# A change to a kernel

A Trainium2 kernel in raw Bass. Each change is traced through the code before it is run; then its result is given, and at the end why.

## The inputs

From the reference program:

~~~python
kernel_name = 'mk_macaron_d1_jaxref_r8_1f7a91'
~~~

The reference program's inputs, by name, type and shape:

~~~text
L0_attn_x: float32 [1, 2048, 128]
L0_attn_in_proj_w: float32 [128, 288]
L0_attn_conv_w: float32 [4, 1, 288]
L0_attn_conv_b: float32 [288]
L0_attn_theta: float32 [1, 1, 32, 4, 4]
L0_attn_decay_slopes: float32 [28]
L0_attn_anchor_slopes: float32 [4]
L0_attn_score_scale: float32 [32]
L0_attn_deriv_logits: float32 [3]
L0_attn_norm_scale: float32 [32]
L0_attn_W_re: float32 [16, 4]
L0_attn_W_im: float32 [16, 4]
L0_attn_out_proj_w: float32 [128, 128]
L0_ffn_gate_w: float32 [8, 128]
L0_ffn_gate_b: float32 [8]
L0_ffn_w1: float32 [8, 512, 128]
L0_ffn_b1: float32 [8, 512]
L0_ffn_w2: float32 [8, 128, 512]
L0_ffn_b2: float32 [8, 128]
~~~

## The kernel

This version passes the check below. Parts that the changes do not touch are left out, as marked.

~~~python
from contextlib import ExitStack
import numpy as np
import concourse.bass as bass
from concourse import mybir
F32 = mybir.dt.float32
BF16 = mybir.dt.bfloat16
I32 = mybir.dt.int32
ALU = mybir.AluOpType
ACT = mybir.ActivationFunctionType
AX = mybir.AxisListType
P = 128
L = 2048
D = 128
NT = L // P
GT = 4
NG = NT // GT
CH = GT * P
E = 8
HID = 512
HC = HID // P
NBLK = NT + E - 1
RING = 6
LEAD = 3
TURNS = (NBLK - LEAD) // RING
TAIL = LEAD + TURNS * RING
K = 32
H = D // K
M = 4
A = 4
CK = 4
PAD = CK - 1
TOTAL = 2 * D + K
EPS = 1e-5
ROUND = 12582912.0
ROUND_POS = 8388608.0
TWO_PI = float(np.nextafter(np.float32(2 * np.pi), np.float32(0)))
RSQRT_SEED = float(0x5F3759DF)
S_DIV = 1.0 / (2.0 * H * M)
class Steps:
    def __init__(self, engine, semaphore):
        self.engine, self.semaphore, self.count = engine, semaphore, 0
    def did(self, instruction):
        self.count += 1
        instruction.then_inc(self.semaphore, 1)
    def wait(self):
        self.engine.wait_ge(self.semaphore, self.count)
    def then(self, instruction):
        self.did(instruction)
        self.wait()
def build(nc, x, gate_w, gate_b, w1, b1, w2, b2, in_w, conv_w, conv_b, theta, score_par, deriv,
          norm_scale, w_reim, out_w, out):
    with ExitStack() as ctx:
        def sb(name, shape, dt=F32):
            return ctx.enter_context(nc.sbuf_tensor(name, shape, dt))
        def pb(name, shape=(P, 512), dt=F32):
            return ctx.enter_context(nc.psum_tensor(name, list(shape), dt))
        def sem(name):
            return ctx.enter_context(nc.semaphore(name))
        pairs = nc.dram_tensor("pairs", (L, 2 * D), F32, kind="Internal").ap()
        x1_rows = nc.dram_tensor("x1_rows", (L, D), F32, kind="Internal").ap()
# ... lines 61 to 73 left out
        dmix = sb("dmix", [P, 8])
        ns_sb = sb("ns_sb", [P, 2, M])
        wri_sb = sb("wri_sb", [P, 2, M, H])
        wbd_sb = sb("wbd_sb", [P, 2 * M, K, H])
        ow_sb = sb("ow_sb", [P, D])
        ident = sb("ident", [P, P])
        head_mask = sb("head_mask", [P, K])
        before = sb("before", [P, P], BF16)
        ones_b = sb("ones_b", [P, P], BF16)
        first_tile = sb("first_tile", [P, E, NT])
        rev_e = sb("rev_e", [P, E])
        ones_e = sb("ones_e", [P, E])
        blk_no = sb("blk_no", [P, NBLK])
        tok_no = sb("tok_no", [P, 1])
        tile_no = sb("tile_no", [P, NT])
        slot_no = sb("slot_no", [P, P], BF16)
        no_tok = sb("no_tok", [P, NBLK])
        half_pi = sb("half_pi", [P, 1])
        round_c = sb("round_c", [P, 1])
        expand = sb("expand", [P, P])
        tw = sb("tw", [P, CH])
        anchor = sb("anchor", [P, 4])
        head_i = sb("head_i", [P, 1], I32)
        xr = sb("xr", [P, NT, D])
        xn = sb("xn", [P, NT, D])
        rows = sb("rows", [P, RING, 2, D])
        res = sb("res", [P, NBLK, D])
        st = sb("st", [P, NT, 6])
        ln = sb("ln", [P, 8, NT])
        lg = sb("lg", [P, E, NT])
        oh = sb("oh", [P, E, NT], BF16)
        rt = sb("rt", [P, 2, E, NT])
        re8 = sb("re8", [P, 4, E])
        mx = sb("mx", [P, NT])
        slot_b = sb("slot_b", [P, 2, NT])
        inv = sb("inv", [P, 2, NBLK])
        tok_i = sb("tok_i", [P, NBLK], I32)
        cmp_b = sb("cmp_b", [1, NBLK, E])
        exp_f = sb("exp_f", [1, NBLK])
        exp_i = sb("exp_i", [1, NBLK], I32)
        xT = sb("xT", [P, PAD + L])
        xsT = sb("xsT", [P, 2, P])
        w1_now = sb("w1_now", [P, 2, HID])
        hT = sb("hT", [P, 2, HID])
        zs = sb("zs", [P, PAD + CH])
        sx = sb("sx", [P, CH])
        pw = sx
        val = sb("val", [P, 2, CH])
        gate = sb("gate", [P, NG, CH])
        in_blk = val[:, :, :].rearrange("p i n -> p (i n)").bitcast(BF16)[:, 0:NT * 3 * NBLK].rearrange(
            "p (n i b) -> p n i b", i=3, b=NBLK)
        ub = sb("ub", [P, M, CH])
# ... lines 126 to 128 left out
        pos = hT[:, 0, :]
        ga, g_sb = w1_now[:, 0, :], w1_now[:, 1, :]
        dmx = sb("dmx", [P, 2, CH])
        ygt = hT[:, 1, :]
        imb = sb("imb", [P, M, CH])
        num = sb("num", [P, 2 * M + 1, CH])
        carry = sb("carry", [P, 2 * M + 1, 1])
        sq = sb("sq", [P, 2 * M + 1, CH])
        nw = sb("nw", [P, 3, P + GT])
        rs = rows[:, 0:2, :, :].rearrange("p r i (k h) -> p (r i) k h", h=H)
        ln1 = sb("ln1", [P, 5])
        p_t = pb("p_t")
        p_m = pb("p_m")
        p_a = pb("p_a")
        p_b = pb("p_b")
        p_c = pb("p_c")
        p_d = pb("p_d")
        p_y = pb("p_y")
        p_x = pb("p_x")
        in_slot = w1_now[:, :, :].rearrange("p i n -> p (i n)").bitcast(BF16).rearrange("p (n s) -> p n s", s=P)
        INV = p_c[:, 0:2 * NBLK].rearrange("p (i b) -> p i b", b=NBLK)
        p_h = (p_a, p_b)
        p_xs, p_ys = (p_x, p_t), (p_y, p_m)
        p_hd = (p_y, p_x)
        p_turned = lambda q: (p_t, p_d, p_c, p_b)[q % NG] if q < 2 * NG else p_t
        LOG = p_m[:, 0:P].rearrange("p (n e) -> p n e", e=E)
        RANK = p_m[:, P:2 * P].rearrange("p (e n) -> p e n", e=E)
        TOT = p_m[:, 2 * P:3 * P].rearrange("p (e n) -> p e n", e=E)
        SQS = p_m[:, 3 * P:4 * P]
        s_x = [sem(f"s_x{g}") for g in range(NG)]
        s_small = sem("s_small")
        s_w1 = sem("s_w1")
        s_w2 = sem("s_w2")
        s_b = sem("s_b")
        s_pairs = sem("s_pairs")
        s_x1 = [sem(f"s_x1{g}") for g in range(NG)]
        s_rows = [sem(f"s_rows{i}") for i in range(RING)]
        s_scat = sem("s_scat")
        const_ready = sem("const_ready")
        pos_ready = sem("pos_ready")
        wz_ready = sem("wz_ready")
# ... lines 170 to 178 left out
        lg_done = sem("lg_done")
        oh_ready = sem("oh_ready")
        rank_done = sem("rank_done")
        slot_ready = sem("slot_ready")
        in_blk_ready = sem("in_blk_ready")
        in_slot_ready = sem("in_slot_ready")
        inv_done = sem("inv_done")
        tok_ready = sem("tok_ready")
# ... lines 187 to 207 left out
        val_ready = sem("val_ready")
# ... lines 209 to 225 left out
        sq_done = sem("sq_done")
# ... lines 227 to 230 left out
        dve_step = sem("dve_step")
        pool_step = sem("pool_step")
        act_step = sem("act_step")
        N_SMALL = 12 * 16
        def xn_waits(engine, q, n):
            if q >= 2 * NG:
                engine.wait_ge(xn_ready, 2 * 2 * NG + GT * (q - 2 * NG) + n + 1)
            else:
                engine.wait_ge(xn_ready, 2 * q + min(n + 1, 2))
                if n >= 2:
                    engine.wait_ge(xna_ready, 2 * q + n - 1)
        block = ctx.enter_context(nc.Block())
        @block.sync
        def _(sp):
            x_v = x.rearrange("(n p) d -> p n d", p=P)
            x1_v = x1_rows.rearrange("(n p) d -> p n d", p=P)
            for g in range(NG):
                sp.dma_start(xr[:, GT * g:GT * (g + 1), :], x_v[:, GT * g:GT * (g + 1), :]).then_inc(s_x[g], 16)
            for dst, src in ((gw_sb[:, :], gate_w), (gb_sb[:, :], gate_b.broadcast_to([P, E])),
                             (inw_sb[:, :], in_w),
# ... lines 251 to 261 left out
            def store_pairs(f):
                for g in range(NG):
                    t = slice(GT * g, GT * (g + 1))
                    if f == 0:
                        sp.wait_ge(s_x[g], 16)
                        xn_waits(sp, g, GT - 1)
                    else:
                        sp.wait_ge(x_ready, g + 1)
                        xn_waits(sp, 2 * NG + g, GT - 1)
                    sp.dma_start(pairs_v[:, t, 0, :], xn[:, t, :]).then_inc(s_pairs, 16)
                    sp.dma_start(pairs_v[:, t, 1, :], xr[:, t, :]).then_inc(s_pairs, 16)
# ... lines 273 to 280 left out
        def _(pool):
            steps = Steps(pool, pool_step)
            g_ = nc.gpsimd
            steps.did(g_.memset(ident[:, :], 0.0))
            steps.did(g_.memset(half_pi[:, :], float(np.pi / 2)))
            steps.did(g_.memset(round_c[:, :], ROUND))
            steps.did(g_.memset(head_mask[:, :], 1.0))
            steps.did(g_.memset(before[:, :], 1.0))
            steps.did(g_.memset(ones_b[:, :], 1.0))
            steps.did(g_.memset(first_tile[:, :, :], 1.0))
            steps.did(g_.memset(ones_e[:, :], 1.0))
            steps.did(g_.memset(carry[:, :, :], 0.0))
            steps.did(g_.memset(xT[:, 0:PAD], 0.0))
            steps.did(g_.iota(rev_e[:, :], pattern=[[-1, E]], base=E, channel_multiplier=0, allow_small_or_imprecise_dtypes=True))
            steps.did(g_.iota(blk_no[:, :], pattern=[[1, NBLK]], base=0, channel_multiplier=0, allow_small_or_imprecise_dtypes=True))
            steps.did(g_.iota(tok_no[:, :], pattern=[[0, 1]], base=0, channel_multiplier=1, allow_small_or_imprecise_dtypes=True))
            steps.did(g_.iota(tile_no[:, :], pattern=[[1, NT]], base=1, channel_multiplier=0, allow_small_or_imprecise_dtypes=True))
            steps.did(g_.iota(slot_no[:, :], pattern=[[1, P]], base=0, channel_multiplier=0, allow_small_or_imprecise_dtypes=True))
            steps.did(g_.iota(no_tok[:, :], pattern=[[P, NBLK]], base=L + P, channel_multiplier=1, allow_small_or_imprecise_dtypes=True))
            steps.did(g_.memset(rows[:, :, :, :], 0.0))
            steps.did(g_.iota(head_i[:, :], pattern=[[0, 1]], base=0, channel_multiplier=1))
            steps.did(g_.memset(expand[:, :], 1.0))
            steps.wait()
            steps.did(g_.affine_select(out=ident[:, :], in_=ident[:, :], compare_op=ALU.not_equal, fill=1.0, base=0,
                                       pattern=[[-1, P]], channel_multiplier=1))
            steps.did(g_.affine_select(out=before[:, :], in_=before[:, :], compare_op=ALU.is_ge, fill=0.0, base=-1,
                                       pattern=[[1, P]], channel_multiplier=-1))
            steps.did(g_.memset(first_tile[:, :, 0:1], 0.0))
            steps.then(g_.affine_select(out=head_mask[:, :], in_=head_mask[:, :], compare_op=ALU.is_ge, fill=0.0, base=0,
                                        pattern=[[-H, K]], channel_multiplier=1))
            g_.affine_select(out=head_mask[:, :], in_=head_mask[:, :], compare_op=ALU.is_ge, fill=0.0, base=H - 1,
                             pattern=[[H, K]], channel_multiplier=-1).then_inc(const_ready, 1)
            pool.wait_ge(const_ready, 1)
            for c in range(NG):
                g_.iota(pos[K * c:K * (c + 1), :], pattern=[[1, CH]], base=CH * c, channel_multiplier=0, allow_small_or_imprecise_dtypes=True).then_inc(pos_ready, 1)
                pool.wait_ge(pos_ready, c + 1)
            for c in range(NG):
# ... lines 318 to 321 left out
            g_.tensor_tensor(cw_sb[:, :, :], cw_sb[:, :, :],
                             inw_sb[:, 0:2 * D].rearrange("p (a n) -> p a n", a=1).broadcast_to([P, CK, 2 * D]),
                             ALU.mult).then_inc(wz_ready, 1)
            g_.tensor_scalar(th_sb[:, :], th_sb[:, :], float(1 / (2 * np.pi)), 0.0, ALU.mult, ALU.add).then_inc(th_ready, 1)
            steps.then(g_.tensor_tensor(wri_sb[:, :, :, :], wri_sb[:, :, :, :],
                                        ns_sb[:, :, :].rearrange("p r (m a) -> p r m a", a=1).broadcast_to([P, 2, M, H]), ALU.mult))
# ... lines 328 to 332 left out
            def token_blocks(f):
                pool.wait_ge(slot_ready, f + 1)
                col = lambda ap: ap.rearrange("p (n a) -> p n a", a=1).broadcast_to([P, NT, NBLK])
                g_.tensor_tensor(in_blk[:, :, 0, :], in_blk[:, :, 2, :], col(tile_no[:, :]), ALU.mult).then_inc(in_blk_ready, 1)
                g_.tensor_scalar(in_blk[:, :, 1, :], in_blk[:, :, 2, :], tok_no[:, 0:1], 0.0, ALU.mult, ALU.add).then_inc(in_blk_ready, 1)
            def blocks(f):
                b0 = NBLK * f
                dst = (x1_rows, out)[f]
                def gather(b):
                    g_.indirect_dma_start(out=rows[:, b % RING, :, :].rearrange("p i d -> p (i d)"), out_offset=None, in_=pairs[:, :],
                                          in_offset=bass.IndirectOffsetOnAxis(ap=tok_i[:, b:b + 1], axis=0),
                                          bounds_check=L - 1, oob_is_err=False).then_inc(s_rows[b % RING], 16)
                def scatter(b):
                    pool.wait_ge(yb_ready, b + b0 + 1)
                    g_.indirect_dma_start(out=dst[:, :], out_offset=bass.IndirectOffsetOnAxis(ap=tok_i[:, b:b + 1], axis=0),
                                          in_=res[:, b, :], in_offset=None,
                                          bounds_check=L - 1, oob_is_err=False).then_inc(s_scat, 16)
                pool.wait_ge(tok_ready, f + 1)
                pool.wait_ge(s_pairs, 16 * 2 * NG * (f + 1))
                for b in range(RING):
                    gather(b)
                for b in range(NBLK):
                    scatter(b)
                    if b + RING < NBLK:
                        gather(b + RING)
            def phases(c):
                x_c = val[:, c % 2, :]
                pool.wait_ge(val_ready, c + 1)
                if c >= 1:
                    pool.wait_ge(r_ready, c)
# ... lines 363 to 371 left out
            def imag(c):
                pool.wait_ge(g_ready, c + 1)
                pool.wait_ge(sin_ready, c + 1)
                if c >= 1:
                    pool.wait_ge(im_sums, M * c)
                g_.tensor_tensor(imb[:, :, :], sn[:, :, :],
                                 g_sb.rearrange("p (a n) -> p a n", a=1).broadcast_to([P, M, CH]), ALU.mult).then_inc(im_ready, 1)
            def add_squares(c):
                pool.wait_ge(sq_ready, 3 * (c + 1))
                steps.then(g_.tensor_tensor(sq[:, 0:4, :], sq[:, 0:4, :], sq[:, 4:8, :], ALU.add))
                steps.then(g_.tensor_tensor(sq[:, 0:2, :], sq[:, 0:2, :], sq[:, 2:4, :], ALU.add))
                g_.tensor_tensor(sq[:, 0, :], sq[:, 0, :], sq[:, 1, :], ALU.add).then_inc(sqs_ready, 1)
# ... lines 384 to 402 left out
        def _(act):
            steps = Steps(act, act_step)
            def normalise(f):
                act.wait_ge(rstd_ready, f + 1)
                if f:
                    act.wait_ge(xt_done, NG)
                    act.wait_ge(s_pairs, 16 * 2 * NG)
                for g in range(NG):
                    for n in range(GT * g + 2, GT * (g + 1)):
                        nc.scalar.activation(xn[:, n, :], xr[:, n, :], ACT.Identity, scale=ln[:, 6, n:n + 1],
                                             bias=ln[:, 3, n:n + 1]).then_inc(xna_ready, 1)
            def to_free(q):
                g = q % NG
                act.wait_ge(xt_done, q + 1)
                nc.scalar.copy(xT[:, PAD + CH * g:PAD + CH * (g + 1)], p_turned(q)[:, :]).then_inc(xT_ready, 1)
# ... lines 418 to 428 left out
            def blocks(f):
                b0 = NBLK * f
                def copy_x(b, r):
                    act.wait_ge(tx_done, b + b0 + 1)
                    if isinstance(b, int) and r + b0 >= 2:
                        act.wait_ge(h_done, b + b0 - 1)
                    nc.scalar.copy(xsT[:, r % 2, :], p_xs[r % 2][:, 0:P]).then_inc(xsT_ready, 1)
                def copy_w1(b, r):
                    e = act.value_load(exp_i[0:1, bass.ds(b, 1)], min_val=0, max_val=E - 1)
                    if isinstance(b, int) and r + b0 >= 2:
                        act.wait_ge(h_done, b + b0 - 1)
                    nc.scalar.copy(w1_now[:, r % 2, :], w1_sb[:, bass.ds(e, 1), :].rearrange("p a h -> p (a h)")).then_inc(w1_ready, 1)
                act.wait_ge(tok_ready, f + 1)
                if f == 0:
                    act.wait_ge(s_w1, 16)
                copy_w1(0, 0)
                copy_x(0, 0)
                copy_w1(1, 1)
                copy_x(1, 1)
                for b in range(LEAD):
                    copy_x(b + 2, b + 2)
                    copy_w1(b + 2, b + 2)
                with act.Fori(0, TURNS) as t:
                    for r in range(LEAD, LEAD + RING):
                        copy_x(t * RING + (r + 2), r + 2)
                        copy_w1(t * RING + (r + 2), r + 2)
            def values(c):
                act.wait_ge(zv_done, c + 1)
                if c >= 2:
                    act.wait_ge(poly_ready, c - 1)
                nc.scalar.activation(val[:, c % 2, :], p_a[:, :], ACT.Identity, bias=cbv_sb[:, 0:1]).then_inc(val_ready, 1)
            def score_copy():
                act.wait_ge(s_done, 1)
                nc.scalar.copy(zs[:, 0:PAD], p_y[:, 0:PAD]).then_inc(zs_ready, 1)
                nc.scalar.copy(zs[:, PAD:PAD + CH], p_x[:, :]).then_inc(zs_ready, 1)
            def score_exp():
                act.wait_ge(sx_ready, 1)
                nc.scalar.activation(sx[:, :], sx[:, :], ACT.Exp).then_inc(ex_ready, 1)
            def gates(c):
                act.wait_ge(zg_done, c + 1)
                nc.scalar.activation(gate[:, c, :], p_b[:, :], ACT.Silu, bias=cbv_sb[:, 1:2]).then_inc(gate_ready, 1)
            def round_phase(c):
                act.wait_ge(u_ready, M * (c + 1))
                if c >= 1:
                    act.wait_ge(sin_ready, c)
                nc.scalar.activation(vb[:, :, :], ub[:, :, :], ACT.Identity, bias=round_c[:, :]).then_inc(v_ready, 1)
            def trig(c):
                act.wait_ge(r_ready, c + 1)
                if c >= 2:
                    act.wait_ge(re_sums, M * (c - 1))
                nc.scalar.activation(cs[:, c % 2, :, :], vb[:, :, :], ACT.Abs).then_inc(abs_ready, 1)
                if c >= 1:
                    act.wait_ge(im_ready, c)
                nc.scalar.activation(sn[:, :, :], vb[:, :, :], ACT.Sin, scale=-TWO_PI).then_inc(sin_ready, 1)
                act.wait_ge(abs_ready, c + 1)
                nc.scalar.activation(cs[:, c % 2, :, :], cs[:, c % 2, :, :], ACT.Sin, scale=-TWO_PI, bias=half_pi[:, :]).then_inc(cos_ready, 1)
            def squares(c):
                if c >= 1:
                    act.wait_ge(sq_done, c)
                act.wait_ge(re_sums, M * (c + 1))
                nc.scalar.activation(sq[:, 0:M, :], num[:, 0:M, :], ACT.Square).then_inc(sq_ready, 1)
                act.wait_ge(dmx_ready, c + 1)
                nc.scalar.activation(sq[:, 2 * M, :], dmx[:, c % 2, :], ACT.Square, scale=float(np.sqrt(EPS / S_DIV / H))).then_inc(sq_ready, 1)
                act.wait_ge(im_sums, M * (c + 1))
                nc.scalar.activation(sq[:, M:2 * M, :], num[:, M:2 * M, :], ACT.Square).then_inc(sq_ready, 1)
            blocks(0)
            normalise(1)
            to_free(NG)
            to_free(NG + 1)
            to_free(NG + 2)
            to_free(NG + 3)
            values(0)
            score_copy()
            round_phase(0)
            score_exp()
            values(1)
            gates(0)
            trig(0)
            round_phase(1)
            values(2)
            gates(1)
            for c in range(NG + 2):
                if c + 1 < NG:
                    trig(c + 1)
                if c < NG:
                    squares(c)
                if c + 2 < NG:
                    round_phase(c + 2)
                    gates(c + 2)
                if c + 3 < NG:
                    values(c + 3)
                if c >= 2:
                    to_free(2 * NG + c - 2)
            blocks(1)
        @block.tensor
        def _(pe):
            mm = nc.tensor.matmul
            pe.wait_ge(const_ready, 1)
            def turn(q):
                if q > 2 * NG:
                    pe.wait_ge(xT_ready, q)
                for n in range(GT):
                    xn_waits(pe, q, n)
                    last = nc.tensor.transpose(p_turned(q)[:, P * n:P * (n + 1)], xn[:, GT * (q % NG) + n, :], ident[:, :])
                last.then_inc(xt_done, 1)
            def logits(q):
                g = q % NG
                pe.wait_ge(xT_ready, q + 1)
                if q >= 2 * NG:
                    pe.wait_ge(tok_ready, 1)
                for n in range(GT * g, GT * (g + 1)):
                    last = mm(LOG[:, n, :], xT[:, PAD + P * n:PAD + P * (n + 1)], gw_sb[:, :], start=True, stop=True)
                last.then_inc(lg_done, 1)
            def ranks(f):
                pe.wait_ge(oh_ready, f + 1)
                oh_v = oh[:, :, :].rearrange("p e n -> p (e n)")
                mm(p_m[:, P:2 * P], before[:, :], oh_v, start=True, stop=True)
                mm(p_m[:, 2 * P:3 * P], ones_b[:, :], oh_v, start=True, stop=True).then_inc(rank_done, 1)
            def slot_tokens(f):
                pe.wait_ge(in_blk_ready, 2 * (f + 1))
                for n in range(NT):
                    if n % GT == 0:
                        pe.wait_ge(in_slot_ready, NG * f + n // GT + 1)
                    last = mm(p_c[:, 0:2 * NBLK], in_slot[:, n, :], in_blk[:, n, 0:2, :].rearrange("p i b -> p (i b)"),
                              start=(n == 0), stop=(n == NT - 1))
                last.then_inc(inv_done, 1)
            def blocks(f):
                b0 = NBLK * f
                def turn_x(b, r, t=0):
                    gathers = f * ((NBLK - r % RING + RING - 1) // RING) + r // RING + 1
                    pe.wait_ge(s_rows[r % RING], t * 16 + 16 * gathers)
                    nc.tensor.transpose(p_xs[r % 2][:, 0:P], rows[:, r % RING, 0, :], ident[:, :]).then_inc(tx_done, 1)
                def expert(b):
                    return pe.value_load(exp_i[0:1, bass.ds(b, 1)], min_val=0, max_val=E - 1)
                def hidden(b, r):
                    pe.wait_ge(xsT_ready, b + b0 + 1)
                    pe.wait_ge(w1_ready, b + b0 + 1)
                    for j in range(HC):
                        last = mm(p_h[r % 2][:, P * j:P * (j + 1)], w1_now[:, r % 2, P * j:P * (j + 1)], xsT[:, r % 2, :], start=True, stop=True)
                    last.then_inc(h_done, 1)
                def expert_out(b, r, e):
                    pe.wait_ge(hT_ready, b + b0 + 1)
                    if r + b0 >= 2:
                        pe.wait_ge(yb_ready, b + b0 - 1)
                    for j in range(HC):
                        last = mm(p_ys[r % 2][:, 0:P], hT[:, r % 2, P * j:P * (j + 1)],
                                  w2_sb[:, bass.ds(e, 1), j, :].rearrange("p a d -> p (a d)"),
                                  start=(j == 0), stop=(j == HC - 1))
                    last.then_inc(y_done, 1)
                pe.wait_ge(ids_ready, f + 1)
                turn_x(0, 0)
                turn_x(1, 1)
                hidden(0, 0)
                pe.wait_ge(s_w2, 16)
                for b in range(LEAD):
                    e = expert(b)
                    turn_x(b + 2, b + 2)
                    hidden(b + 1, b + 1)
                    expert_out(b, b, e)
                with pe.Fori(0, TURNS) as t:
                    for r in range(LEAD, LEAD + RING):
                        e = expert(t * RING + r)
                        turn_x(t * RING + (r + 2), r + 2, t)
                        hidden(t * RING + (r + 1), r + 1)
                        expert_out(t * RING + r, r, e)
                for b in range(TAIL, NBLK):
                    if b + 1 < NBLK:
                        hidden(b + 1, b + 1)
                    expert_out(b, b, expert(b))
            def scores():
                for c in range(NG):
                    mm(p_x[K * c:K * (c + 1), :], inw_sb[:, 2 * D:TOTAL], xT[:, PAD + CH * c:PAD + CH * (c + 1)], start=True, stop=True)
                    last = mm(p_y[K * c:K * (c + 1), 0:PAD], inw_sb[:, 2 * D:TOTAL], xT[:, CH * c:CH * c + PAD], start=True, stop=True)
                last.then_inc(s_done, 1)
            def project_values(c):
                if c >= 1:
                    pe.wait_ge(val_ready, c)
                for j in range(CK):
                    last = mm(p_a[:, :], cw_sb[:, j, 0:D], xT[:, CH * c + j:CH * c + j + CH], start=(j == 0), stop=(j == CK - 1))
                last.then_inc(zv_done, 1)
            def project_gates(c):
                if c >= 1:
                    pe.wait_ge(gate_ready, c)
                for j in range(CK):
                    last = mm(p_b[:, :], cw_sb[:, j, D:2 * D], xT[:, CH * c + j:CH * c + j + CH], start=(j == 0), stop=(j == CK - 1))
                last.then_inc(zg_done, 1)
            def spread(dst, src):
                return nc.tensor.transpose(dst, src.rearrange("p k h -> p (k h)"), ident[:, :])
            def weights(c):
                pe.wait_ge(pw_ready, 1)
                if c >= 1:
                    pe.wait_ge(pwp_used, c)
                rows_c = slice(K * c, K * (c + 1))
                mm(p_c[:, :], expand[rows_c, :], pw[rows_c, :], start=True, stop=True).then_inc(pwp_done, 1)
            def square_sums(c):
                pe.wait_ge(sqs_ready, c + 1)
                if c >= 1:
                    pe.wait_ge(rs_ready, c)
                for n in range(GT):
                    for i in (0, 2 * M):
                        last = mm(SQS[:, K * n:K * (n + 1)], sq[:, i, P * n:P * (n + 1)], head_mask[:, :],
                                  start=(i == 0), stop=(i == 2 * M))
                last.then_inc(sq_done, 1)
            def heads(c):
                if c >= 2:
                    pe.wait_ge(yt_ready, c - 1)
                else:
                    pe.wait_ge(zs_ready, 2)
                for i in range(2 * M):
                    if i == 0:
                        pe.wait_ge(re_sums, M * (c + 1))
                    if i == M:
                        pe.wait_ge(im_sums, M * (c + 1))
                    last = mm(p_hd[c % 2][:, :], wbd_sb[:, i, :, :].rearrange("p k h -> p (k h)"), num[:, i, :],
                              start=(i == 0), stop=(i == 2 * M - 1))
                last.then_inc(w_done, 1)
            def spread_rs(c):
                pe.wait_ge(rs_ready, c + 1)
                if c >= 1:
                    pe.wait_ge(x_ready, c)
                for n in range(GT):
                    last = spread(p_d[:, P * n:P * (n + 1)], rs[:, n, :, :])
                last.then_inc(rsp_done, 1)
            def outputs(c):
                pe.wait_ge(yt_ready, c + 1)
                for n in range(GT):
                    last = mm(p_d[:, P * n:P * (n + 1)], ygt[:, P * n:P * (n + 1)], ow_sb[:, :], start=True, stop=True)
                last.then_inc(o_done, 1)
            pe.wait_ge(s_small, N_SMALL)
            turn(0)
# ... lines 659 to 670 left out
            pe.wait_ge(xT_ready, NG + 2)
            project_values(0)
            pe.wait_ge(xT_ready, 2 * NG)
            scores()
            project_values(1)
            project_gates(0)
            weights(0)
            project_gates(1)
            weights(1)
            project_values(2)
            for c in range(NG + 2):
                if 1 <= c <= NG:
                    square_sums(c - 1)
                if c < NG:
                    heads(c)
                if c + 2 < NG:
                    weights(c + 2)
                    project_gates(c + 2)
                if 1 <= c <= NG:
                    spread_rs(c - 1)
                if c + 3 < NG:
                    project_values(c + 3)
                if c >= 2:
                    turn(2 * NG + c - 2)
                if 1 <= c <= NG:
                    outputs(c - 1)
                if c >= 2:
                    logits(2 * NG + c - 2)
            ranks(1)
            slot_tokens(1)
            blocks(1)
        @block.vector
        def _(dve):
            steps = Steps(dve, dve_step)
            v = nc.vector
            ts, tt, stt = v.tensor_scalar, v.tensor_tensor, v.scalar_tensor_tensor
            def over(ap, n):
                return ap.rearrange("p (a m) -> p a m", a=1).broadcast_to([ap.shape[0], n, ap.shape[1]])
            def each(ap, n):
                return ap.rearrange("p (m a) -> p m a", a=1).broadcast_to([ap.shape[0], ap.shape[1], n])
            def rsqrt(y, a, t):
                steps.then(ts(y.bitcast(I32), a.bitcast(I32), -0.5, RSQRT_SEED, ALU.mult, ALU.add))
                for _ in range(3):
                    steps.then(stt(t, y, -0.5, y, ALU.mult, ALU.mult))
                    steps.then(tt(t, t, a, ALU.mult))
                    steps.then(stt(y, t, 1.5, y, ALU.add, ALU.mult))
            def moments(n0, nt, var, loads=None):
                tiles = slice(0, nt)
                for n in range(nt):
                    if loads and n % GT == 0:
                        dve.wait_ge(loads[(n0 + n) // GT], 16)
                    steps.did(v.bn_stats(st[:, n, :], xr[:, n0 + n, :]))
                steps.wait()
                steps.did(tt(ln[:, 0, tiles], st[:, tiles, 1], st[:, tiles, 4], ALU.subtract))
                steps.did(tt(ln[:, 1, tiles], st[:, tiles, 1], st[:, tiles, 4], ALU.add))
# ... lines 726 to 730 left out
            def normalise(q, n0, rstd, ahead=0):
                tiles = range(2) if q < 2 * NG else range(GT)
                for n in tiles:
                    ts(xn[:, n0 + n, :], xr[:, n0 + n, :], ln[:, 4, ahead + n:ahead + n + 1], rstd[:, ahead + n:ahead + n + 1],
                       ALU.subtract, ALU.mult).then_inc(xn_ready, 1)
            def norm(f):
                moments(0, NT, ln[:, 5, :], loads=(s_x, s_x1)[f])
                rsqrt(ln[:, 6, :], ln[:, 5, :], ln[:, 7, :])
                stt(ln[:, 3, :], ln[:, 4, :], -1.0, ln[:, 6, :], ALU.mult, ALU.mult).then_inc(rstd_ready, 1)
                if f:
                    dve.wait_ge(xt_done, NG)
                    dve.wait_ge(s_pairs, 16 * 2 * NG)
                for g in range(NG):
                    normalise(NG * f + g, GT * g, ln[:, 6, :], GT * g)
            def route(f):
                dve.wait_ge(lg_done, NG * (f + 1))
                by_token = lg[:, :, :].rearrange("p e n -> p n e")
                steps.then(tt(by_token, LOG, over(gb_sb[:, :], NT), ALU.add))
                steps.then(v.tensor_reduce(mx[:, :], by_token, AX.X, ALU.max))
                steps.then(tt(rt[:, 0, :, :], lg[:, :, :], over(mx[:, :], E), ALU.is_equal))
                steps.then(tt(rt[:, 0, :, :], rt[:, 0, :, :], each(rev_e[:, :], NT), ALU.mult))
                steps.then(v.tensor_reduce(mx[:, :], rt[:, 0, :, :].rearrange("p e n -> p n e"), AX.X, ALU.max))
                tt(oh[:, :, :], rt[:, 0, :, :], over(mx[:, :], E), ALU.is_equal).then_inc(oh_ready, 1)
                dve.wait_ge(rank_done, f + 1)
                steps.then(v.tensor_tensor_scan(rt[:, 1, :, :].rearrange("p e n -> p (e n)"),
                                                first_tile[:, :, :].rearrange("p e n -> p (e n)"),
                                                p_m[:, 2 * P:3 * P], 0.0, ALU.mult, ALU.add))
                steps.did(tt(rt[:, 0, :, :], rt[:, 1, :, :], TOT, ALU.subtract))
                steps.then(ts(re8[:, 0, :], rt[:, 1, :, NT - 1], 1.0 / P, 0.5 - 1.0 / (2 * P), ALU.mult, ALU.add))
                steps.did(tt(rt[:, 0, :, :], rt[:, 0, :, :], RANK, ALU.add))
                steps.then(ts(re8[:, 0, :], re8[:, 0, :], ROUND_POS, ROUND_POS, ALU.add, ALU.subtract))
                steps.then(v.tensor_tensor_scan(re8[:, 1, :], ones_e[:, :], re8[:, 0, :], 0.0, ALU.mult, ALU.add))
                steps.did(tt(cmp_b[:, :, :], each(blk_no[0:1, :], E), over(re8[0:1, 1, :], NBLK), ALU.is_ge))
                steps.then(tt(re8[:, 2, :], re8[:, 1, :], re8[:, 0, :], ALU.subtract))
                steps.then(stt(rt[:, 0, :, :], each(re8[:, 2, :], NT), float(P), rt[:, 0, :, :], ALU.mult, ALU.add))
                steps.then(tt(rt[:, 0, :, :], rt[:, 0, :, :], oh[:, :, :], ALU.mult))
                steps.then(v.tensor_reduce(mx[:, :], rt[:, 0, :, :].rearrange("p e n -> p n e"), AX.X, ALU.add))
                steps.then(ts(slot_b[:, 0, :], mx[:, :], 1.0 / P, 1.0 / (2 * P) - 0.5, ALU.mult, ALU.add))
                steps.then(ts(slot_b[:, 0, :], slot_b[:, 0, :], ROUND, ROUND, ALU.add, ALU.subtract))
                steps.did(stt(slot_b[:, 1, :], slot_b[:, 0, :], -float(P), mx[:, :], ALU.mult, ALU.add))
                tt(in_blk[:, :, 2, :], each(slot_b[:, 0, :], NBLK), over(blk_no[:, :], NT), ALU.is_equal).then_inc(slot_ready, 1)
                steps.wait()
                for n in range(0, NT, GT):
                    for m in range(n, n + GT):
                        last = ts(in_slot[:, m, :], slot_no[:, :], slot_b[:, 1, m:m + 1], None, ALU.is_equal)
                    last.then_inc(in_slot_ready, 1)
                steps.then(v.tensor_reduce(exp_f[:, :], cmp_b[:, :, :], AX.X, ALU.add))
                ts(exp_i[:, :], exp_f[:, :], float(E - 1), None, ALU.min).then_inc(ids_ready, 1)
                dve.wait_ge(inv_done, f + 1)
                steps.then(ts(inv[:, 0, :], INV[:, 0, :], 0.0, None, ALU.is_equal))
                steps.then(tt(inv[:, 0, :], inv[:, 0, :], no_tok[:, :], ALU.mult))
                steps.then(stt(inv[:, 0, :], INV[:, 0, :], float(P), inv[:, 0, :], ALU.mult, ALU.add))
                stt(tok_i[:, :], inv[:, 0, :], -float(P), INV[:, 1, :], ALU.add, ALU.add).then_inc(tok_ready, 1)
                dve.wait_ge(ids_ready, f + 1)
                dve.wait_ge(tok_ready, f + 1)
            def blocks(f):
                b0 = NBLK * f
                def relu(b, r):
                    e = dve.value_load(exp_i[0:1, bass.ds(b, 1)], min_val=0, max_val=E - 1)
                    dve.wait_ge(h_done, b + b0 + 1)
                    if isinstance(b, int) and r + b0 >= 2:
                        dve.wait_ge(y_done, b + b0 - 1)
                    for j in range(HC):
                        last = ts(hT[:, r % 2, P * j:P * (j + 1)], p_h[r % 2][:, P * j:P * (j + 1)],
                                  b1_sb[:, bass.ds(e, 1), j], 0.0, ALU.add, ALU.max)
                    last.then_inc(hT_ready, 1)
                    return e
                def add_x(b, r, e):
                    tt(rows[:, r % RING, 1, :], rows[:, r % RING, 1, :],
                       b2_sb[:, bass.ds(e, 1), :].rearrange("p a d -> p (a d)"), ALU.add).then_inc(xb_ready, 1)
                def sums(b, r):
                    dve.wait_ge(y_done, b + b0 + 1)
                    dve.wait_ge(xb_ready, b + b0 + 1)
                    stt(res[:, bass.ds(b, 1), :].rearrange("p a d -> p (a d)"), p_ys[r % 2][:, 0:P], 0.5,
                        rows[:, r % RING, 1, :], ALU.mult, ALU.add).then_inc(yb_ready, 1)
                if f == 0:
                    dve.wait_ge(s_b, 32)
                    dve.wait_ge(b2_ready, 1)
                add_x(0, 0, relu(0, 0))
                for b in range(LEAD):
                    add_x(b + 1, b + 1, relu(b + 1, b + 1))
                    sums(b, b)
                with dve.Fori(0, TURNS) as t:
                    for r in range(LEAD, LEAD + RING):
                        e = relu(t * RING + (r + 1), r + 1)
                        add_x(t * RING + (r + 1), r + 1, e)
                        sums(t * RING + r, r)
                for b in range(TAIL, NBLK):
                    if b + 1 < NBLK:
                        add_x(b + 1, b + 1, relu(b + 1, b + 1))
                    sums(b, b)
            def prelude():
                dve.wait_ge(s_small, N_SMALL)
                dve.wait_ge(pos_ready, NG)
                slope = sp_sb[:, CK + 2:CK + 3]
                ts(ln1[:, 0:1].bitcast(I32), slope.bitcast(I32), 0x7FFFFFFF, None, ALU.bitwise_and).then_inc(pre_dve, 1)
                steps.then(v.tensor_reduce(dmix[:, 0:1], dl_sb[:, :], AX.X, ALU.max))
                ts(dl_sb[:, :], dl_sb[:, :], dmix[:, 0:1], None, ALU.subtract).then_inc(pre_dve, 1)
                steps.then(ts(head_i[:, :], head_i[:, :], K - 1, None, ALU.bitwise_and))
                steps.then(ts(anchor[:, 0:1], head_i[:, :], float(K - A), None, ALU.is_ge))
# ... lines 831 to 842 left out
                steps.then(ts(ln1[:, 4:5], slope, 0.0, None, ALU.max))
                stt(ln1[:, 0:1], ln1[:, 3:4], -2.0, ln1[:, 4:5], ALU.mult, ALU.subtract).then_inc(pre_dve, 1)
                dve.wait_ge(pre_act, 2)
                steps.then(v.tensor_reduce(dmix[:, 1:2], dl_sb[:, :], AX.X, ALU.add))
                steps.then(v.reciprocal(dmix[:, 2:3], dmix[:, 1:2]))
                steps.then(ts(dmix[:, 3:6], dl_sb[:, :], dmix[:, 2:3], None, ALU.mult))
                ts(dmix[:, 6:7], dmix[:, 5:6], -1.0, None, ALU.mult).then_inc(dmix_ready, 1)
                dve.wait_ge(dmix_ready, 1)
            def score_weights():
                tap = lambda j: sp_sb[:, j:j + 1]
                dve.wait_ge(zs_ready, 2)
                steps.then(ts(sx[:, :], zs[:, PAD:PAD + CH], tap(CK - 1), sp_sb[:, CK:CK + 1], ALU.mult, ALU.add))
                for j in range(CK - 1):
                    steps.then(stt(sx[:, :], zs[:, j:j + CH], tap(j), sx[:, :], ALU.mult, ALU.add))
                steps.then(ts(sx[:, :], sx[:, :], sp_sb[:, CK + 1:CK + 2], -20.0, ALU.mult, ALU.max))
                ts(sx[:, :], sx[:, :], 20.0, None, ALU.min).then_inc(sx_ready, 1)
            def time_weights():
                dve.wait_ge(ex_ready, 1)
                dve.wait_ge(pre_act, 3)
                tt(pw[:, :], sx[:, :], tw[:, :], ALU.mult).then_inc(pw_ready, 1)
            def reduce_phase(c):
                dve.wait_ge(v_ready, c + 1)
                stt(vb[:, :, :], vb[:, :, :], ROUND, ub[:, :, :], ALU.subtract, ALU.subtract).then_inc(r_ready, 1)
            def envelope(c):
                dve.wait_ge(poly_ready, c + 1)
                dve.wait_ge(pwp_done, c + 1)
                if c >= 1:
                    dve.wait_ge(im_ready, c)
                stt(g_sb, ga, dmix[:, 3:4], p_c[:, :], ALU.add, ALU.mult).then_inc(g_ready, 1)
                if c >= 1:
                    dve.wait_ge(dmx_ready, c)
                v.tensor_tensor_scan(num[:, 2 * M, :], p_c[:, :], tw[:, :], carry[:, 2 * M, :], ALU.add, ALU.bypass).then_inc(pwp_used, 1)
                dve.wait_ge(pwp_used, c + 1)
                steps.then(v.tensor_copy(carry[:, 2 * M, :], num[:, 2 * M, CH - 1:CH]))
                if c >= 2:
                    dve.wait_ge(sq_ready, 3 * (c - 1))
                ts(dmx[:, c % 2, :], num[:, 2 * M, :], 1e-4, None, ALU.max).then_inc(dmx_ready, 1)
            def real(c):
                dve.wait_ge(cos_ready, c + 1)
                dve.wait_ge(g_ready, c + 1)
                tt(cs[:, c % 2, :, :], cs[:, c % 2, :, :], over(g_sb, M), ALU.mult).then_inc(re_ready, 1)
            def running_sums(c):
                dve.wait_ge(re_ready, c + 1)
# ... lines 886 to 896 left out
            def tail(c_rs, c_ln):
                if c_ln is not None:
                    dve.wait_ge(o_done, c_ln + 1)
                    t = slice(GT * c_ln, GT * (c_ln + 1))
                    tt(xr[:, t, :], xr[:, t, :], p_d[:, :].rearrange("p (n d) -> p n d", d=D), ALU.add).then_inc(x_ready, 1)
                    dve.wait_ge(x_ready, c_ln + 1)
                    moments(GT * c_ln, GT, nw[:, 0, P:P + GT])
                if c_rs is not None:
                    dve.wait_ge(sq_done, c_rs + 1)
                    steps.then(ts(nw[:, 0, 0:P], SQS, S_DIV, None, ALU.mult))
                used = slice(0 if c_rs is not None else P, P + GT if c_ln is not None else P)
                rsqrt(nw[:, 1, used], nw[:, 0, used], nw[:, 2, used])
                if c_rs is not None:
                    if c_rs >= 1:
                        dve.wait_ge(rsp_done, c_rs)
                    v.tensor_copy(rs[:, :, :, :].rearrange("p n k h -> p (n k) h"), each(nw[:, 1, 0:P], H)).then_inc(rs_ready, 1)
                if c_ln is not None:
                    dve.wait_ge(xt_done, 2 * NG)
                    normalise(2 * NG + c_ln, GT * c_ln, nw[:, 1, P:P + GT])
            def add_last_squares():
                dve.wait_ge(sq_ready, 3 * NG)
                steps.then(tt(sq[:, 0:4, :], sq[:, 0:4, :], sq[:, 4:8, :], ALU.add))
                steps.then(tt(sq[:, 0:2, :], sq[:, 0:2, :], sq[:, 2:4, :], ALU.add))
                tt(sq[:, 0, :], sq[:, 0, :], sq[:, 1, :], ALU.add).then_inc(sqs_ready, 1)
            def gated(c):
                dve.wait_ge(rsp_done, c + 1)
                dve.wait_ge(gate_ready, c + 1)
                if c >= 1:
                    dve.wait_ge(o_done, c)
                steps.then(tt(ygt, gate[:, c, :], p_d[:, :], ALU.mult))
                dve.wait_ge(w_done, c + 1)
                tt(ygt, ygt, p_hd[c % 2][:, :], ALU.mult).then_inc(yt_ready, 1)
            norm(0)
            prelude()
# ... lines 931 to 934 left out
            time_weights()
            reduce_phase(0)
            envelope(0)
            real(0)
            reduce_phase(1)
            for c in range(NG + 2):
                if c < NG:
                    running_sums(c)
                if c + 1 < NG:
                    envelope(c + 1)
                    real(c + 1)
                if c >= 1:
                    tail(c - 1 if c <= NG else None, c - 2 if c >= 2 else None)
                if c + 2 < NG:
                    reduce_phase(c + 2)
                if 1 <= c <= NG:
                    gated(c - 1)
                if c == NG - 1:
                    add_last_squares()
            route(1)
            blocks(1)
def kernel(**inputs):
    import concourse.bacc as _bacc
    from concourse.bass_utils import run_bass_kernel_spmd as _run
    a = {k.removeprefix("L0_"): np.asarray(v) for k, v in inputs.items()}
    wri = np.stack([a["attn_W_re"].reshape(H, M, H), a["attn_W_im"].reshape(H, M, H)], axis=1)
    slopes = np.concatenate([a["attn_decay_slopes"], a["attn_anchor_slopes"]])
    ns = a["attn_norm_scale"].reshape(2, H, M).transpose(1, 0, 2)
    heads = np.concatenate([a["attn_conv_w"].reshape(CK, TOTAL)[:, 2 * D:], a["attn_conv_b"][None, 2 * D:],
                            a["attn_score_scale"][None], slopes[None]]).T
    arrays = {
        "x": a["attn_x"].reshape(L, D),
        "gate_w": a["ffn_gate_w"].T,
        "gate_b": a["ffn_gate_b"].reshape(1, E),
        "w1": a["ffn_w1"].transpose(2, 0, 1),
        "b1": a["ffn_b1"].reshape(E, HC, P).transpose(2, 0, 1),
        "w2": a["ffn_w2"].reshape(E, D, HC, P).transpose(3, 0, 2, 1),
        "b2": a["ffn_b2"].reshape(1, E * D),
        "in_w": a["attn_in_proj_w"],
        "conv_w": a["attn_conv_w"].reshape(CK, TOTAL)[:, :2 * D].reshape(1, CK * 2 * D),
        "conv_b": a["attn_conv_b"].reshape(1, TOTAL),
        "theta": a["attn_theta"].reshape(K * H, M),
        "score_par": np.broadcast_to(heads, (NG, K, CK + 3)).reshape(P, CK + 3),
        "deriv": a["attn_deriv_logits"].reshape(1, 3),
        "norm_scale": np.broadcast_to(ns, (K, H, 2, M)).reshape(P, 2, M),
        "w_reim": np.broadcast_to(wri, (K, H, 2, M, H)).reshape(P, 2, M, H),
        "out_w": a["attn_out_proj_w"],
    }
    arrays = {k: np.ascontiguousarray(v) for k, v in arrays.items()}
    nc = _bacc.Bacc("TRN2", target_bir_lowering=False, num_devices=1)
    args = [nc.dram_tensor(f"in_{k}", v.shape, mybir.dt.from_np(v.dtype), kind="ExternalInput").ap()
            for k, v in arrays.items()]
    out = nc.dram_tensor("out_x", (L, D), F32, kind="ExternalOutput").ap()
    build(nc, *args, out)
    r = _run(nc, [{f"in_{k}": v for k, v in arrays.items()}], core_ids=[0])
    return r.results[0]["out_x"].reshape(1, L, D)
~~~

## The check

Each version is built for the chip and then run in the instruction-level simulator with its race detector on. The run must end, and the outputs must be finite and agree with the reference within bounds. A version can fail by a data race, a semaphore race, a deadlock, NaN or inf, wrong values, a read of memory that it has not written, or a refusal by the build. The simulator fills memory that was never written with NaN and refuses most reads of bytes that still belong to an earlier tile. The race detector takes semaphore waits and drains, with what follows from them, as order. Queue order serves between TensorE's matmuls and transposes, except in the row-tile case below; on another engine it does not order a compute instruction's write after an earlier compute instruction's read, whatever the distance. It also counts as data races, when nothing orders them, two engines on one PSUM bank and 32-partition quadrant, reads included; two matmuls from different row tiles of one tiling mode into one bank and quadrant; and two Pool instructions in which different Q7 cores both read or both write the same 16 partitions, the cores being counted from each operand's start partition. A wait on an engine's compute instruction covers its earlier compute instructions. Most reads of SBUF or PSUM bytes last written under another tensor's name are refused, padding included.

## Change 1, to the kernel above

~~~diff
--- before.py
+++ after.py
@@ -86,7 +86,7 @@
         blk_no = sb("blk_no", [P, NBLK])
         tok_no = sb("tok_no", [P, 1])
         tile_no = sb("tile_no", [P, NT])
-        slot_no = sb("slot_no", [P, P], BF16)
+        slot_no = sb("slot_no", [P, P, NT], BF16)
         no_tok = sb("no_tok", [P, NBLK])
         half_pi = sb("half_pi", [P, 1])
         round_c = sb("round_c", [P, 1])
@@ -105,7 +105,8 @@
         rt = sb("rt", [P, 2, E, NT])
         re8 = sb("re8", [P, 4, E])
         mx = sb("mx", [P, NT])
-        slot_b = sb("slot_b", [P, 2, NT])
+        slot_b = sb("slot_b", [P, NT])
+        slot_s = sb("slot_s", [P, NT], BF16)
         inv = sb("inv", [P, 2, NBLK])
         tok_i = sb("tok_i", [P, NBLK], I32)
         cmp_b = sb("cmp_b", [1, NBLK, E])
@@ -145,7 +146,7 @@
         p_d = pb("p_d")
         p_y = pb("p_y")
         p_x = pb("p_x")
-        in_slot = w1_now[:, :, :].rearrange("p i n -> p (i n)").bitcast(BF16).rearrange("p (n s) -> p n s", s=P)
+        in_slot = w1_now[:, :, :].rearrange("p i n -> p (i n)").bitcast(BF16).rearrange("p (s n) -> p s n", n=NT)
         INV = p_c[:, 0:2 * NBLK].rearrange("p (i b) -> p i b", b=NBLK)
         p_h = (p_a, p_b)
         p_xs, p_ys = (p_x, p_t), (p_y, p_m)
@@ -295,7 +296,7 @@
             steps.did(g_.iota(blk_no[:, :], pattern=[[1, NBLK]], base=0, channel_multiplier=0, allow_small_or_imprecise_dtypes=True))
             steps.did(g_.iota(tok_no[:, :], pattern=[[0, 1]], base=0, channel_multiplier=1, allow_small_or_imprecise_dtypes=True))
             steps.did(g_.iota(tile_no[:, :], pattern=[[1, NT]], base=1, channel_multiplier=0, allow_small_or_imprecise_dtypes=True))
-            steps.did(g_.iota(slot_no[:, :], pattern=[[1, P]], base=0, channel_multiplier=0, allow_small_or_imprecise_dtypes=True))
+            steps.did(g_.iota(slot_no[:, :, :], pattern=[[1, P], [0, NT]], base=0, channel_multiplier=0, allow_small_or_imprecise_dtypes=True))
             steps.did(g_.iota(no_tok[:, :], pattern=[[P, NBLK]], base=L + P, channel_multiplier=1, allow_small_or_imprecise_dtypes=True))
             steps.did(g_.memset(rows[:, :, :, :], 0.0))
             steps.did(g_.iota(head_i[:, :], pattern=[[0, 1]], base=0, channel_multiplier=1))
@@ -506,17 +507,16 @@
             trig(0)
             round_phase(1)
             values(2)
-            gates(1)
             for c in range(NG + 2):
                 if c + 1 < NG:
                     trig(c + 1)
+                    gates(c + 1)
+                if 1 <= c and c + 2 < NG:
+                    values(c + 2)
                 if c < NG:
                     squares(c)
                 if c + 2 < NG:
                     round_phase(c + 2)
-                    gates(c + 2)
-                if c + 3 < NG:
-                    values(c + 3)
                 if c >= 2:
                     to_free(2 * NG + c - 2)
             blocks(1)
@@ -546,10 +546,9 @@
                 mm(p_m[:, 2 * P:3 * P], ones_b[:, :], oh_v, start=True, stop=True).then_inc(rank_done, 1)
             def slot_tokens(f):
                 pe.wait_ge(in_blk_ready, 2 * (f + 1))
+                pe.wait_ge(in_slot_ready, f + 1)
                 for n in range(NT):
-                    if n % GT == 0:
-                        pe.wait_ge(in_slot_ready, NG * f + n // GT + 1)
-                    last = mm(p_c[:, 0:2 * NBLK], in_slot[:, n, :], in_blk[:, n, 0:2, :].rearrange("p i b -> p (i b)"),
+                    last = mm(p_c[:, 0:2 * NBLK], in_slot[:, :, n], in_blk[:, n, 0:2, :].rearrange("p i b -> p (i b)"),
                               start=(n == 0), stop=(n == NT - 1))
                 last.then_inc(inv_done, 1)
             def blocks(f):
@@ -683,6 +682,8 @@
                     square_sums(c - 1)
                 if c < NG:
                     heads(c)
+                if c >= 3:
+                    logits(2 * NG + c - 3)
                 if c + 2 < NG:
                     weights(c + 2)
                     project_gates(c + 2)
@@ -694,8 +695,7 @@
                     turn(2 * NG + c - 2)
                 if 1 <= c <= NG:
                     outputs(c - 1)
-                if c >= 2:
-                    logits(2 * NG + c - 2)
+            logits(3 * NG - 1)
             ranks(1)
             slot_tokens(1)
             blocks(1)
@@ -765,20 +765,15 @@
                 steps.then(stt(rt[:, 0, :, :], each(re8[:, 2, :], NT), float(P), rt[:, 0, :, :], ALU.mult, ALU.add))
                 steps.then(tt(rt[:, 0, :, :], rt[:, 0, :, :], oh[:, :, :], ALU.mult))
                 steps.then(v.tensor_reduce(mx[:, :], rt[:, 0, :, :].rearrange("p e n -> p n e"), AX.X, ALU.add))
-                steps.then(ts(slot_b[:, 0, :], mx[:, :], 1.0 / P, 1.0 / (2 * P) - 0.5, ALU.mult, ALU.add))
-                steps.then(ts(slot_b[:, 0, :], slot_b[:, 0, :], ROUND, ROUND, ALU.add, ALU.subtract))
-                steps.did(stt(slot_b[:, 1, :], slot_b[:, 0, :], -float(P), mx[:, :], ALU.mult, ALU.add))
-                tt(in_blk[:, :, 2, :], each(slot_b[:, 0, :], NBLK), over(blk_no[:, :], NT), ALU.is_equal).then_inc(slot_ready, 1)
-                steps.wait()
-                for n in range(0, NT, GT):
-                    for m in range(n, n + GT):
-                        last = ts(in_slot[:, m, :], slot_no[:, :], slot_b[:, 1, m:m + 1], None, ALU.is_equal)
-                    last.then_inc(in_slot_ready, 1)
+                steps.then(ts(slot_b[:, :], mx[:, :], 1.0 / P, 1.0 / (2 * P) - 0.5, ALU.mult, ALU.add))
+                steps.then(ts(slot_b[:, :], slot_b[:, :], ROUND, ROUND, ALU.add, ALU.subtract))
+                tt(in_blk[:, :, 2, :], each(slot_b[:, :], NBLK), over(blk_no[:, :], NT), ALU.is_equal).then_inc(slot_ready, 1)
+                steps.then(stt(slot_s[:, :], slot_b[:, :], -float(P), mx[:, :], ALU.mult, ALU.add))
+                tt(in_slot, over(slot_s[:, :], P), slot_no[:, :, :], ALU.is_equal).then_inc(in_slot_ready, 1)
                 steps.then(v.tensor_reduce(exp_f[:, :], cmp_b[:, :, :], AX.X, ALU.add))
                 ts(exp_i[:, :], exp_f[:, :], float(E - 1), None, ALU.min).then_inc(ids_ready, 1)
                 dve.wait_ge(inv_done, f + 1)
-                steps.then(ts(inv[:, 0, :], INV[:, 0, :], 0.0, None, ALU.is_equal))
-                steps.then(tt(inv[:, 0, :], inv[:, 0, :], no_tok[:, :], ALU.mult))
+                steps.then(stt(inv[:, 0, :], INV[:, 0, :], 0.0, no_tok[:, :], ALU.is_equal, ALU.mult))
                 steps.then(stt(inv[:, 0, :], INV[:, 0, :], float(P), inv[:, 0, :], ALU.mult, ALU.add))
                 stt(tok_i[:, :], inv[:, 0, :], -float(P), INV[:, 1, :], ALU.add, ALU.add).then_inc(tok_ready, 1)
                 dve.wait_ge(ids_ready, f + 1)
@@ -947,10 +942,10 @@
                     tail(c - 1 if c <= NG else None, c - 2 if c >= 2 else None)
                 if c + 2 < NG:
                     reduce_phase(c + 2)
+                if c == NG - 1:
+                    add_last_squares()
                 if 1 <= c <= NG:
                     gated(c - 1)
-                if c == NG - 1:
-                    add_last_squares()
             route(1)
             blocks(1)
 def kernel(**inputs):
~~~

### Trace

1. Diff in order, without judgement.
 - `slot_no` becomes [P, P, NT] BF16: 4096 bytes per partition, up from 256.
 - `slot_b` loses its second plane. `slot_s` [P, NT] BF16 is new.
 - `in_slot` is viewed as "p s n" over `w1_now`.
 - The Pool iota for `slot_no` gets the pattern [[1,P],[0,NT]].
 - ACT: `gates(1)` leaves the prologue, and `gates`/`values` move inside the loop.
 - PE `slot_tokens`: one wait on `in_slot_ready` >= f+1, and stationary operand `in_slot[:, :, n]`.
 - PE loop: `logits(2*NG+c-3)` comes right after `heads(c)`; `logits(3*NG-1)` follows the loop. LOG lies in `p_m`.
 - DVE `route`: one compare fills `in_slot`, and the two first `inv` steps merge into one.
 - DVE loop: `add_last_squares()` now precedes `gated`.

2. New operands. `in_slot` holds 2*512*4 = 4096 bytes, which is 128*16 BF16, so the view fits exactly. `over(slot_s[:, :], P)` is [P, 128, 16], matching `slot_no` and `in_slot`. `slot_s` holds 0..127, exact in BF16. For fixed n, `in_slot[:, :, n]` is 128 columns with step 16, each asking slot(token, n) == s, as before. The stationary operand is in SBUF with an element step along the partition, which fits the operand form. The fused `stt` has one PSUM input (INV) and one SBUF input, within the limit of one PSUM tensor input. The space total cannot be formed because declarations are left out.

3. New names and waits in `route`. `slot_s` is written under `steps.then` before the compare reads it. `slot_b` is completed by `steps.then` before both its readers. `slot_no` is written by Pool before `steps.wait()` and the `const_ready` increment; `dve.wait_ge(pos_ready, NG)` in `prelude`, on later Pool instructions, covers it. `in_slot_ready` rises once per pass, so 1 then 2 match f+1. `inv_done` still follows all 16 matmuls, and ACT's `copy_w1` overwrites `w1_now` only after `tok_ready`. These close.

4. Does the ACT reorder drop or repeat work? The loop gives c=0: trig(1), gates(1), squares(0), round_phase(2). c=1: trig(2), gates(2), values(3), squares(1), round_phase(3). c=2: trig(3), gates(3), squares(2), to_free(8). Values 0..3 and gates 0..3 each occur once.

5. Can that order hang? PE `project_gates(2)` waits `gate_ready` 2, from gates(1) after trig(1). trig(1) needs `r_ready` 2 (reduce_phase(1), before the DVE loop) and `im_ready` 1, which rests on `weights(0)`, already issued. gates(2) needs `zg_done` 3, after `weights(2)`, which needs `pwp_used` 2 from envelope(1) at DVE c=0. values(3) needs `zv_done` 4 from `project_values(3)` at PE c=0, which waits `val_ready` 3, given in the prologue. gates(3) needs `zg_done` 4 at PE c=1, after `pwp_used` 3 from envelope(2). Pool's calling order and the rest of `phases` are left out. values(3) now follows trig(2), which needs imag(1); no cycle appears in the printed lines.

6. `add_last_squares` before gated(2) at DVE c=3 waits `sq_ready` 12, thus ACT squares(3). That needs `sq_done` 3 from PE `square_sums(2)`, and the sums of running_sums(3), earlier on DVE. ACT's preceding to_free(8) needs turn(8) at PE c=2. None needs gated(2). `sqs_ready` reaches 4 only after square_sums(2) consumed 3. No cycle, and no ambiguous wait.

7. Logits coverage: c=3,4,5 give q=8,9,10, and the trailing call gives 11. `route(1)` waits `lg_done` 8, and each q waits `xT_ready` q+1; the `lg_done` total matches if the first pass left out gives NG, as `route(0)` needs. For q=8, `xT_ready` 9 comes from to_free(8), following turn(8) at c=2. This is available when PE reaches c=3, so no hang.

8. What else sits in LOG's bank? `p_m` is [P, 512] fp32, 2 KiB, one bank on all four quadrants. LOG is columns 0..127, and SQS is `p_m[:, 3 * P:4 * P]`. DVE `tail` reads SQS: `steps.then(ts(nw[:, 0, 0:P], SQS, S_DIV, None, ALU.mult))`. Does anything keep the moved logits off that read?

9. PE at c=3 runs `square_sums(2)`, whose last matmul raises `sq_done` to 3, then `heads(3)`, then `logits(8)`, then `spread_rs(2)`. DVE at c=3 runs running_sums(3), then tail(2, 1), which reads SQS after `dve.wait_ge(sq_done, c_rs + 1)` = 3. The first signal after that read is `rs_ready` 3. `pe.wait_ge(rs_ready, c + 1)` is in `spread_rs(2)`, which now comes after the logits.

10. Could another wait imply it? heads(3) waits `yt_ready` 2 (gated(1) at DVE c=2), `re_sums` 16 and `im_sums` 16; the sums precede tail(2, 1) on DVE. `logits(8)` waits `xT_ready` 9, from ACT to_free(8) on `xt_done` 9 by turn(8), whose xn came from tail(1, 0); and `tok_ready` 1 from the first pass. None follows the SQS read of tail(2, 1). Formerly the logits came after `outputs(c-1)`, whose `yt_ready` wait put the whole of tail(c-1) before them.

11. So PE writes LOG columns of `p_m` while DVE may read SQS from the same bank and quadrants. The PSUM page of the Trainium skill says disjoint columns of one bank and quadrant still collide between two engines. The pattern repeats at c=4: `square_sums(3)`, then `logits(9)`, against the read in tail(3, 2), with `rs_ready` 4 awaited only in `spread_rs(3)`. At c=5 `logits(10)` follows `outputs(3)` of c=4, which waits `yt_ready` 4, so that trip is ordered.

12. Ranking: the numeric rewrite and the reorders of gates, values and the last squares close on printed lines, as far as Pool's order is shown. The lost order between DVE's SQS read and PE's logits in `p_m` is present on every schedule as a missing edge, and no value error or hang comes ahead of it. The forecast is a data race, a PSUM bank conflict between TensorE and VectorE at c=3.

Verdict before the run: it fails with a data race (chance of passing: 4 in 100).

### Result

The version failed with a data race.

~~~text
PsumBankConflict: PSUM bank conflict (core 0): DVE READ(p_m) and the earlier PE WRITE(p_m) both use PSUM bank 1, partitions 0-31, and nothing orders them: the earlier instruction is PE instruction #397 and engine DVE is only synchronized with PE instructions through #385.
Prior Instruction I-2112 :  PE Matmult out=[dt.float32@p_m_set+24:[[512, 128], [1, 8]]] in=[dt.float32@gw_sb_set:[[8, 128], [1, 8]], dt.float32@xT_set+387:[[2051, 128], [1, 128]]] start_tensor_calc=True stop_tensor_calc=True tile_size=(128, 128) tile_position=(0, 0)  update:S[lg_done]++1
Current Instruction I-3884 : DVE TensorScalarPtr wait:S[sq_done]>=3 out=[dt.float32@nw_set:[[396, 128], [1, 128]]] in=[dt.float32@p_m_set+384:[[512, 128], [1, 128]], 0.03125] op0=AluOpType.mult reverse0=False op1=AluOpType.bypass reverse1=False apply_transpose=False is_tensor_scalar_addr=False is_scalar_tensor_tensor=False is_tensor_tensor_scan=False negate_second_output=False  update:S[dve_step]++1
~~~

## Trying a fix

Steps 9 to 11 found this fault. PE #397, a matmul writing LOG at p_m+24, is from logits(8); the DVE read at p_m+384 is SQS in tail(2, 1), whose sq_done>=3 reaches only #385. Moving logits behind spread_rs reuses its rs_ready wait, at c=3 and c=4.

~~~diff
--- before.py
+++ after.py
@@ -683,6 +683,4 @@
                 if c < NG:
                     heads(c)
-                if c >= 3:
-                    logits(2 * NG + c - 3)
                 if c + 2 < NG:
                     weights(c + 2)
@@ -690,4 +688,6 @@
                 if 1 <= c <= NG:
                     spread_rs(c - 1)
+                if c >= 3:
+                    logits(2 * NG + c - 3)
                 if c + 3 < NG:
                     project_values(c + 3)
~~~

rs_ready 3 and 4 follow the SQS reads, so logits(8) and logits(9) come after them; sq_done 4 covers logits(8) before the last read. At c=5 no SQS read remains. The rs_ready signals need only earlier PE work, so no cycle arises, and lg_done keeps its count. No space is added. The remaining risk is a second fault in the gate, value or square reorder, or in the second routing pass. Chance of passing: 88 in 100.

The patched version passed the check.

The pass confirms that the printed order now holds in the simulator; the patched version was not run on a chip. The patch cures the fault and adds little order beyond it. It gives up the overlap of `logits(8)` and `logits(9)` with the DVE work up to `rs_ready` 3 and 4, but keeps them ahead of `turn` and `outputs`. A `rs_ready` wait in front of the logits at both turns would serve too.

## Why change 1 failed

The rule is that TensorE may write a PSUM bank and quadrant only when ordered against every VectorE read there, other columns included. In the passing kernel `logits(8)` stood after `outputs(1)` at `c=2`: `yt_ready` 2 put it behind the read in `tail(1, 0)`, and `sq_done` 3, raised later, put the next read behind it. The change moved it later in PE order, past `square_sums(2)` and its `sq_done` 3, but not past a wait for `rs_ready` 3, so neither side of the pair waited for the other.

A chip is at risk too: the Trainium skill's PSUM page says that such a write and read raise `PSUM_COLLISION` if they overlap in time; not run.

The trace in hindsight. The forecast was right. Steps 8 to 11 decided it, and the message names the pair they found.

Step 9 says "The first signal after that read is `rs_ready` 3". That is loose: the read itself raises `dve_step`, as the message prints. No printed PE line waits on `dve_step`, so the conclusion holds; `rs_ready` 3 is the first that PE awaits. Step 10 names only the `yt_ready` half of the old order: for `logits(8)` that covered the read in `tail(1, 0)`, while against the read in `tail(2, 1)` it was `sq_done` 3 that ordered the pair.

Steps 5 and 6 rest partly on the left-out Pool order and `phases`, and step 7 on the first-pass logits left out. That the patched version passed with the orders of gates, values and last squares unchanged settles the hang doubts. The message did not reach the repeat at `c=4` (step 11); in the patched version `rs_ready` 4 stands before `logits(9)`, which closes it too.

To carry over. When a matmul group is moved in a PE loop, list the waits before it and the signals after it, in the old place and in the new. Then check every other engine's access to the banks and quadrants it writes, other columns included: each must be ordered before the group by a wait that stands before it, or after the group by a signal that it or a later PE compute instruction raises, or that PE raises at or after an explicit drain behind the group.
